# A change to a kernel

A Trainium2 kernel in raw Bass. Each change is traced through the code before it is run; then its result is given, and at the end why.

## The inputs

From the reference program:

~~~python
kernel_name = 'mk_xattn_ffn_d1_seqx_r4_ef2cb3'
~~~

The reference program's inputs, by name, type and shape:

~~~text
x: float32 [16, 256, 512]
fside_S2_0: float32 [256]
ctx_2048: float32 [16, 256, 512]
L0_xattn_k: float32 [32, 512]
L0_ffn_gate_w: float32 [64, 512]
L0_ffn_gate_up_proj: float32 [64, 512, 384]
L0_ffn_down_proj: float32 [64, 192, 512]
L0_ffn_shared_gate_w: float32 [384, 512]
L0_ffn_shared_up_w: float32 [384, 512]
L0_ffn_shared_down_w: float32 [512, 384]
~~~

## The kernel

This version passes the check below. Parts that the changes do not touch are left out, as marked.

~~~python
from contextlib import ExitStack
import numpy as np
import concourse.bass as bass
from concourse import mybir
F32 = mybir.dt.float32
F32R = mybir.dt.float32r
BF16 = mybir.dt.bfloat16
I32 = mybir.dt.int32
U32 = mybir.dt.uint32
ALU = mybir.AluOpType
ACT = mybir.ActivationFunctionType
AX = mybir.AxisListType
P = 128
B, D, L = 16, 256, 512
NH = 8
NT = D // NH
T = B * D
NC = L // P
E, K, CAP = 64, 6, 128
I = 192
# ... lines 21 to 39 stand in the diff
        def ps(name, banks=1):
# ... lines 41 to 63 stand in the diff
        cT = sb("cT", [P, 2, NC, P])
        split = sb("split", [P, 2 * 2 * NC * KVC], F32R)
        kv = split[:].rearrange("p (s a c n) -> p s a c n", s=2, a=2, c=NC)
        kvp = [ring[:, 3, 0:KVC], ring[:, 3, KVC:2 * KVC], ring[:, 0, SI * NC:]]
        kv3 = [ring[:, 1, SI * NC:], ring[:, 2, SI * NC:]]
        z = sb("z", [P, 4, 512])
        zz = [z[:, 2 * n:2 * n + 2, :].rearrange("p s n -> p (s n)") for n in range(2)]
        kin, kpad = z[0:NT, 0, :], zz[1][0:NT, 0:L + P]
# ... lines 72 to 78 stand in the diff
        st2, mv2, sd2, rs2, nb2 = sb("st2", [P, 6]), sb("mv2", [P, 2]), sb("sd2", [P, 1]), sb("rs2", [P, 1]), sb("nb2", [P, 1])
        m8 = sb("m8", [P, 8])
        sc = sb("sc", [P, E + 2])
# ... lines 82 to 101 stand in the diff
        at = 2 * (n_gu + n_d)
        xTs = split[:, at:at + 4 * L].rearrange("p (s a c n) -> p s a c n", s=2, a=2, c=NC)
        hTs = split[:, at + 4 * L:at + 4 * L + 4 * SI].rearrange("p (s a c n) -> p s a c n", s=2, a=2, c=SI // P)
        c_d = split[0:IH, 0:8 * L].rearrange("p (s a c n) -> p s a c n", s=2, a=2, c=2)
# ... lines 106 to 115 stand in the diff
        TA, TB, OT, DX = ps("TA"), ps("TB"), ps("OT"), ps("DX")
        DN = [OT, DX]
        k_in, consts_in, small_in = sem("k_in"), sem("consts_in"), sem("small_in")
        gate_w_in, sh_gu_in, sh_down_in = sem("gate_w_in"), sem("sh_gu_in"), sem("sh_down_in")
        dve_setup, k_turned, k_high, k_low, filters_out, pads_out = sem("dve_setup"), sem("k_turned"), sem("k_high"), sem("k_low"), sem("filters_out"), sem("pads_out")
        dve_turn, pool_turn = sem("dve_turn"), sem("pool_turn")
        w_ps, w_sb = sem("w_ps"), sem("w_sb")
        tile_in, filter_in, g_ready = [sem("tile_in0"), sem("tile_in1")], sem("filter_in"), sem("g_ready")
        skip_in = [sem("skip_in0"), sem("skip_in1")]
        ln1_mean, ln1_var, ln1_sd, ln1_rstd = sem("ln1_mean"), sem("ln1_var"), sem("ln1_sd"), sem("ln1_rstd")
        ln1_nb, ln2_nb, kvp_ready, kv_high = sem("ln1_nb"), sem("ln2_nb"), sem("kvp_ready"), sem("kv_high")
        skip_ready = sem("skip_ready")
        b_xT_lo, b_hT_lo, sh_lo = sem("b_xT_lo"), sem("b_hT_lo"), sem("sh_lo")
        v_ready, w_ready = sem("v_ready"), sem("w_ready")
        vT_ps, cT_ps, dx_ps, vT_sb, cT_sb = sem("vT_ps"), sem("cT_ps"), sem("dx_ps"), sem("vT_sb"), sem("cT_sb")
        kv_ready, conv_done, z_done, o_done = sem("kv_ready"), sem("conv_done"), sem("z_done"), sem("o_done")
        dc_ready, xr_ready, oT_ps, x1_ready = sem("dc_ready"), sem("xr_ready"), sem("oT_ps"), sem("x1_ready")
# ... lines 133 to 151 stand in the diff
        c_hid, c_hT_ps, c_hT_sb, c_down = sem("c_hid"), sem("c_hT_ps"), sem("c_hT_sb"), sem("c_down")
        c_hT_lo, c_d_high, c_d_low = sem("c_hT_lo"), sem("c_d_high"), sem("c_d_low")
        eo_ready, added = sem("eo_ready"), sem("added")
        def rows(dram, h):
            return dram.rearrange("(b h i) l -> h b i l", b=B, i=NH)[h]
        def landed(n, s, each):
            return (n - s) * (each // 2) + each
        def among(n, *numbers):
            return isinstance(n, int) and n in numbers
# ... lines 161 to 178 left out
        def _(sp):
            def load_rows(h, s):
                sp.dma_start(xt[:, s, :], rows(x_f, h)).then_inc(tile_in[s], 16)
                sp.dma_start(ct[:, s, :], rows(c_f, h)).then_inc(tile_in[s], 16)
            def load_filter(h):
                parts, whole = filters[h, 0, 0:L], filters[h, 2, L - P:L]
                sp.dma_start(gr[:], bass.AP(parts.tensor, parts.offset, [[1, P], [L + P, 2], [1, L]])).then_inc(filter_in, 16)
                sp.dma_start(gr0[:], bass.AP(whole.tensor, whole.offset, [[1, P], [1, P]])).then_inc(filter_in, 16)
            def load_skip(h, s):
                row = skip_v[h]
# ... lines 189 to 195 stand in the diff
            sp.wait_ge(k_high, 1)
            sp.wait_ge(k_low, 1)
            for part in range(2):
# ... lines 199 to 212 stand in the diff
                         sh_up.rearrange("(a p) l -> p a l", p=P)).then_inc(sh_gu_in, 16)
            sp.dma_start(ring[:, 2, 0:NC * SI].rearrange("p (a i) -> p a i", a=NC),
                         sh_down.rearrange("(a p) i -> p a i", p=P)).then_inc(sh_down_in, 16)
            def store(h, s):
# ... lines 217 to 223 stand in the diff
                load_skip(h, s)
# ... lines 225 to 241 left out
            def b_load_xn(t, s):
                if among(t, 0, 1):
                    sp.wait_ge(xT_ps, NT - 1 + t)
# ... lines 245 to 251 stand in the diff
            def b_store(t, s):
                sp.wait_ge(y_ready, t + 1)
                sp.dma_start(rows(out[0:T, :], t), y[:, s, :]).then_inc(y_out[s], 16)
# ... lines 255 to 259 left out
            def b_iteration(t, s, fetch_xn=True, fetch_x1=True, expert=None):
                if fetch_xn:
                    b_load_xn(t + 2, s)
                if expert is not None:
                    weights(sp, expert, expert)
                if not among(t, 0):
# ... lines 266 to 277 stand in the diff
            b_iteration(NT - 1, 1, fetch_xn=False, fetch_x1=False)
            b_store(NT - 1, 1)
            with sp.Fori(0, E // NW - 1) as i:
                for r in range(NW):
                    sp.wait_ge(c_down, i * NW + r + 1)
                    weights(sp, i * NW + r + NW, r)
        @block.tensor
        def _(pe):
            pe.wait_ge(consts_in, 16)
# ... lines 287 to 404 left out
            with pe.Fori(0, 13) as i:
                iteration(i * 2 + 3, 1)
                iteration(i * 2 + 4, 0)
            for h in range(NT - 3, NT):
# ... lines 409 to 425 stand in the diff
                    last = pe.transpose(TA[:, c * P:(c + 1) * P], xn[:, s, c * P:(c + 1) * P], ident)
                last.then_inc(b_xT_ps, 1)
            def b_half(t, s, g):
                for c in range(NC):
                    for a, b in ((0, 0), (0, 1), (1, 0)):
                        last = pe.matmul(Y[2 * s + g][:, 0:SI], xTs[:, s, a, c, :], sh_gu[:, b, c, g * SI:(g + 1) * SI],
                                         start=(c + a + b == 0), stop=(c == NC - 1 and a == 1))
                last.then_inc(up_ps if g else gate_ps, 1)
            def b_turn_hid(t, s):
                pe.wait_ge(b_hid, t + 1)
                if not among(t, 0):
                    pe.wait_ge(b_hT_lo, t)
                for a in range(n_up):
                    last = pe.transpose(TB[:, a * P:(a + 1) * P], hid[:, s, a * P:(a + 1) * P], ident)
                last.then_inc(b_hT_ps, 1)
            def b_out(t, s):
                pe.wait_ge(b_hT_lo, t + 1)
                for c in range(n_up):
                    for a, b in ((0, 0), (0, 1), (1, 0)):
                        last = pe.matmul(DN[s][:, :], hTs[:, s, a, c, :], sh_d[:, b, c, :],
                                         start=(c + a + b == 0), stop=(c == n_up - 1 and a == 1))
                last.then_inc(b_down, 1)
            def b_iteration(t, s, last=False):
                pe.wait_ge(b_xT_lo, t + 1)
                if not last:
                    b_turn(t + 1, 1 - s)
                pe.wait_ge(b_hid, t - 1)
                b_half(t, s, 0)
# ... lines 454 to 460 stand in the diff
            for n in range(4, 7):
# ... lines 462 to 483 left out
            b_turn_hid(0, 0)
# ... lines 485 to 497 stand in the diff
            def c_turn(e, s, g):
                pe.wait_ge(gathered[g], (e - g) * (16 // NG) + 16)
                for c in range(NC):
                    last = pe.transpose(TA[:, c * P:(c + 1) * P], xg[g][:, c * P:(c + 1) * P], ident)
                last.then_inc(c_xT_ps, 1)
# ... lines 503 to 521 left out
            def c_iteration(e, g, first=False, last=False):
                s, r = g % 2, g % NW
                pe.wait_ge(c_xT_sb, e + 1)
                if not last:
                    c_turn(e + 1, 1 - s, (g + 1) % NG)
                pe.wait_ge(weights_in[r], (e - r) * 8 + 32)
                if not (first or among(e, 1)):
                    pe.wait_ge(c_hid, e - 1)
                c_up(e, s, r, 0)
                if not first:
                    c_turn_hid(e - 1, 1 - s)
                c_up(e, s, r, 1)
                if not first:
                    if not among(e, 1, 2):
                        pe.wait_ge(eo_ready, e - 2)
                    c_out(e - 1, 1 - s)
# ... lines 538 to 551 left out
        def _(act):
# ... lines 553 to 604 left out
            def apply2(h, s):
                act.wait_ge(ln2_nb, h + 1)
                if not among(h, 0, 1):
                    act.wait_ge(xn_out[s], landed(h - 2, s, 16))
                act.activation(xn[:, s, :], x1[:, s, :], ACT.Identity, bias=nb2[:, 0:1], scale=rs2[:, 0:1]).then_inc(xn_ready, 1)
            def evacuate_xn(h, s):
# ... lines 611 to 613 left out
                act.activation(xT[:, s, :, :].rearrange("p c n -> p (c n)"), TA[:, :], ACT.Copy).then_inc(xT_sb, 1)
# ... lines 615 to 622 stand in the diff
                act.activation(mk, marked[:, 0:E], ACT.Relu, scale=1.0 / MARK).then_inc(mask_ready, 1)
            def shared_high(n):
# ... lines 625 to 630 left out
                act.activation(part[:, 0, :], bank, ACT.Copy).then_inc(w_sb, 1)
# ... lines 632 to 685 left out
            def b_gate(t, s):
# ... lines 687 to 689 left out
                act.activation(sg[:, s, :], Y[2 * s][:, 0:SI], ACT.Silu).then_inc(b_silu, 1)
            def b_evacuate_hid(t, s):
# ... lines 692 to 694 left out
                act.activation(hTs[:, s, 0, :, :].rearrange("p c n -> p (c n)"), TB[:, 0:SI], ACT.Copy).then_inc(b_hT_sb, 1)
            def b_iteration(t, s):
                if not among(t, NT - 1):
                    b_evacuate(t + 1, 1 - s)
# ... lines 699 to 707 stand in the diff
            b_evacuate(0, 0)
# ... lines 709 to 711 left out
            keep_scores(NT - 2)
# ... lines 713 to 738 stand in the diff
                b_iteration(i * 2 + 4, 0)
            b_iteration(NT - 1, 1)
            b_evacuate_hid(NT - 1, 1)
            def c_evacuate(e, s, first=False):
                act.wait_ge(c_xT_ps, e + 1)
# ... lines 744 to 747 left out
                act.activation(xT[:, s, :, :].rearrange("p c n -> p (c n)"), TA[:, :], ACT.Copy).then_inc(c_xT_sb, 1)
# ... lines 749 to 768 left out
            def c_iteration(e, r, last=False):
                s = r % 2
                if not last:
                    c_evacuate(e + 1, 1 - s, first=(among(e, 0)))
                if not among(e, 0):
                    c_evacuate_hid(e - 1, 1 - s)
                c_gate(e, s)
                c_down_high(e, r)
# ... lines 777 to 786 left out
        def _(pool):
            def product(h, s, c):
# ... lines 789 to 799 left out
                pool.tensor_tensor(to.rearrange("p (b j i) -> p b j i", i=NH, j=NH), a, d,
                                   ALU.mult).then_inc(kvp_ready, 1)
            def low_part(h, s, c):
# ... lines 803 to 806 left out
                pool.tensor_tensor(kv[:, s, 1, c, :], kvp[c], kv[:, s, 0, c, :].bitcast(F32),
                                   ALU.subtract).then_inc(kv_ready, 1)
            def v_ctx(h, s):
                pool.wait_ge(v_ready, h + 1)
# ... lines 811 to 824 stand in the diff
                low_part(h, s, 0)
                product(h, s, 2)
                low_part(h, s, 1)
# ... lines 828 to 835 stand in the diff
                tile(h, h % 2)
            with pool.Fori(0, 14) as i:
# ... lines 838 to 913 stand in the diff
                    dve.wait_ge(v_ready, h)
                dve.reciprocal(rs1[:], sd1[:]).then_inc(ln1_rstd, 1)
            def shift1(h):
                dve.wait_ge(ln1_rstd, h + 1)
                dve.tensor_scalar(nb1[:], mean1[:, 0:1], rs1[:, 0:1], None, ALU.mult).then_inc(ln1_nb, 1)
            def stats2(h, s):
                dve.wait_ge(x1_ready, h + 1)
                dve.bn_stats(st2[:], x1[:, s, :]).then_inc(ln2_stats, 1)
# ... lines 922 to 951 left out
            def add_x1(h, s):
# ... lines 953 to 956 left out
                dve.tensor_tensor(x1[:, s, :], OT[:, :], xr[:, s, :], ALU.add).then_inc(x1_ready, 1)
            def best_logit(h):
                dve.wait_ge(logit_ps, h + 1)
                dve.sem_inc(dve_turn, 1)
                dve.max(m8[:], DX[:, 0:E]).then_inc(max_ready, 1)
# ... lines 962 to 981 stand in the diff
            def experts_marked(h):
                dve.wait_ge(s6_ready, h + 1)
                if not among(h, 0):
                    dve.wait_ge(mask_ready, h)
                dve.sem_inc(dve_turn, 1)
                dve.match_replace(marked[:], s6[:], sc[:], MARK).then_inc(marked_ready, 1)
# ... lines 988 to 991 left out
            def iteration(h, s):
                prev, prev2 = not among(h, 0), not among(h, 0, 1)
# ... lines 994 to 1002 left out
                if prev2:
                    best_scores(h - 2)
                if nxt:
# ... lines 1006 to 1016 stand in the diff
                if prev:
# ... lines 1018 to 1020 left out
                if prev2:
# ... lines 1022 to 1043 left out
            for h in range(2):
                rstd1(h)
                shift1(h)
# ... lines 1047 to 1053 stand in the diff
            with dve.Fori(0, 13) as i:
                iteration(i * 2 + 3, 1)
# ... lines 1056 to 1085 stand in the diff
                                  xTs[:, s, 0, :, :].rearrange("p c n -> p (c n)").bitcast(F32), ALU.subtract).then_inc(b_xT_lo, 1)
            def b_hidden_low(t, s):
                dve.wait_ge(b_hT_sb, t + 1)
                dve.tensor_tensor(hTs[:, s, 1, :, :].rearrange("p c n -> p (c n)"), TB[:, 0:SI],
                                  hTs[:, s, 0, :, :].rearrange("p c n -> p (c n)").bitcast(F32), ALU.subtract).then_inc(b_hT_lo, 1)
            def b_hidden(t, s):
                dve.wait_ge(b_silu, t + 1)
                dve.wait_ge(up_ps, t + 1)
                if not among(t, 0, 1):
                    dve.wait_ge(b_hT_ps, t - 1)
                dve.tensor_tensor(hid[:, s, :], Y[2 * s + 1][:, 0:SI], sg[:, s, :], ALU.mult).then_inc(b_hid, 1)
            def b_result(t, s):
# ... lines 1098 to 1101 left out
                dve.tensor_tensor(y[:, s, :], DN[s][:, :], xr[:, s, :], ALU.add).then_inc(y_ready, 1)
# ... lines 1103 to 1109 left out
            shared_low(7)
# ... lines 1111 to 1119 stand in the diff
            experts_marked(NT - 2)
            shared_low(8)
# ... lines 1122 to 1185 stand in the diff
                    dve.wait_ge(b_hT_ps, NT)
# ... lines 1187 to 1200 stand in the diff
                                  hTs[0:IH, s, 0, 0:2, :].rearrange("p c n -> p (c n)").bitcast(F32), ALU.subtract).then_inc(c_hT_lo, 1)
            def c_down_low(e, r):
                s = r % 2
# ... lines 1204 to 1236 stand in the diff
    from concourse import mybir as _mybir
# ... lines 1238 to 1249 left out
~~~

## The check

Each version is built for the chip and then run in the instruction-level simulator with its race detector on. The run must end, and the outputs must be finite and agree with the reference within bounds. A version can fail by a data race, a semaphore race, a deadlock, NaN or inf, wrong values, a read of memory that it has not written, or a refusal by the build. The simulator fills memory that was never written with NaN and refuses most reads of bytes that still belong to an earlier tile. The race detector takes semaphore waits and drains, with what follows from them, as order. Queue order serves between TensorE's matmuls and transposes, except in the row-tile case below; on another engine it does not order a compute instruction's write after an earlier compute instruction's read, whatever the distance. It also counts as data races, when nothing orders them, two engines on one PSUM bank and 32-partition quadrant, reads included; two matmuls from different row tiles of one tiling mode into one bank and quadrant; and two Pool instructions in which different Q7 cores both read or both write the same 16 partitions, the cores being counted from each operand's start partition. A wait on an engine's compute instruction covers its earlier compute instructions. Most reads of SBUF or PSUM bytes last written under another tensor's name are refused, padding included.

## Change 1, to the kernel above

~~~diff
--- before.py
+++ after.py
@@ -21,19 +21,20 @@
 SI = 2 * I
 IH = I // 2
 KVC = B * NH * NH
+NF = CAP // 8
+MOVE_AT = NF + 2
 EPS = 1e-5
 FLOOR = -87.3
 OTHER, MARK = 1.0, 2.0
+LP = L + E
 NW = 4
 NG = 8
 NY = 4
-NP = 4
 def build(nc, x, skip, ctx_in, k, gate_w, gate_up, down, sh_gate, sh_up, sh_down,
-          c_sq, c_iota, c_rec, c_table, out):
-    xn_rows = nc.dram_tensor("xn_rows", [T + CAP, L], F32, kind="Internal").ap()
+          c_sq, c_order, c_slot, out):
+    xn_rows = nc.dram_tensor("xn_rows", [T + CAP, LP], F32, kind="Internal").ap()
     x1_rows = nc.dram_tensor("x1_rows", [T, L], F32, kind="Internal").ap()
     filters = nc.dram_tensor("filters", [NT, 3, L + P], F32, kind="Internal").ap()
-    table = nc.dram_tensor("table", [CAP * E, 2], F32, kind="Internal").ap()
     with ExitStack() as stack:
         def sb(name, shape, dt=F32):
             return stack.enter_context(nc.sbuf_tensor(name, shape, dt))
@@ -41,23 +42,22 @@
             return stack.enter_context(nc.psum_tensor(name, [P, banks * 512], F32))
         def sem(name):
             return stack.enter_context(nc.semaphore(name))
-        sq = sb("sq", [P, 5, P])
+        sq = sb("sq", [P, 2, P])
         ident, same_b = sq[:, 0, :], sq[:, 1, :]
-        sq16 = sb("sq16", [P, 3, P], BF16)
-        iota = sb("iota", [P, E])
+        ident16 = sb("ident16", [P, P], BF16)
+        slot_c = sb("slot_c", [P, 1])
         eps = sb("eps", [P, 1])
-        zeros = sb("zeros", [P, L])
+        zeros = sb("zeros", [P, LP])
         gate_in = sb("gate_in", [E, L])
         gateT = sb("gateT", [P, NC, E])
         ring = sb("ring", [P, NW, NC * SI + 2 * L])
-        xt = sb("xt", [P, 2, L])
-        ct = sb("ct", [P, 2, L])
+        stage = sb("stage", [P, NG, LP])
+        xt, ct, v, x1 = (stage[:, 2 * n:2 * n + 2, 0:L] for n in range(4))
         gr = sb("gr", [P, 2, L])
         gr0 = sb("gr0", [P, P])
         toep = sb("toep", [P, 2, 2, L], F32R)
         toep0 = sb("toep0", [P, 2, P])
         skip_c = sb("skip_c", [P, 2, 1])
-        v = sb("v", [P, 2, L])
         w = sb("w", [P, 2, L])
         skip_b = sb("skip_b", [P, 2, P])
         vT = sb("vT", [P, 2, NC, P])
@@ -72,7 +72,6 @@
         kparts = [kv[0:NT, 0, part, NC - 1, 0:L + P] for part in range(2)]
         o = sb("o", [P, 2, NC, P])
         xr = sb("xr", [P, 2, L])
-        x1 = sb("x1", [P, 2, L])
         xn = sb("xn", [P, 2, L])
         xT = sb("xT", [P, 2, NC, P])
         mean1, var1, sd1, rs1, nb1 = sb("mean1", [P, 1]), sb("var1", [P, 1]), sb("sd1", [P, 1]), sb("rs1", [P, 1]), sb("nb1", [P, 1])
@@ -82,20 +81,11 @@
         s6 = sb("s6", [P, 8])
         marked = sb("marked", [P, E + 2])
         s8 = sb("s8", [P, 8])
-        i8 = sb("i8", [P, 8], U32)
         sc_all = sb("sc_all", [P, NT, E])
-        s8_all = sb("s8_all", [P, NT, 8])
-        idx_all = sb("idx_all", [P, NT, K])
         mask = sb("mask", [P, NT, E], BF16)
-        pre = sb("pre", [P, NT + 1, E], BF16)
         sums, rinv = sb("sums", [P, NT]), sb("rinv", [P, NT])
-        rec = sb("rec", [P, NT, K, 2])
-        pk = sb("pk", [P, K])
-        slot = sb("slot", [P, NP, K], I32)
-        recs = sb("recs", [P, NP, K, 2])
-        tbl = sb("tbl", [P, E, 2])
+        tok = sb("tok", [P, E])
         idx_i = sb("idx_i", [P, E], I32)
-        idx_g, idx_a = sb("idx_g", [P, NG], I32), sb("idx_a", [P, NY], I32)
         n_gu, n_d = NC * 2 * SI, SI // P * L
         sh_gu = split[:, 0:2 * n_gu].rearrange("p (a c n) -> p a c n", a=2, c=NC)
         sh_d = split[:, 2 * n_gu:2 * (n_gu + n_d)].rearrange("p (a c n) -> p a c n", a=2, c=SI // P)
@@ -106,10 +96,9 @@
         sg = vT[:].rearrange("p s c n -> p s (c n)")[:, :, 0:SI]
         hid = cT[:].rearrange("p s c n -> p s (c n)")[:, :, 0:SI]
         y = o[:].rearrange("p s c n -> p s (c n)")
-        pos = z[:].rearrange("p s (t e) -> p (s t) e", e=E)
-        prod = w[:, 0, 0:K * E].rearrange("p (k e) -> p k e", e=E)
-        onehot = w[:, 1, 0:K * E].rearrange("p (k e) -> p k e", e=E)
-        xg = [buf[:, s, :] for buf in (xt, ct, v, x1) for s in range(2)]
+        place = z[:].rearrange("p s n -> p (s n)")
+        firsts, both, chosen = w[:, 1, 0:CAP], w[0:E, 1, 0:2 * CAP], w[0:E, 0, 0:CAP]
+        xg = [stage[:, g, :] for g in range(NG)]
         eo = [y[:, 0, :], y[:, 1, :], w[:, 0, :], w[:, 1, :]]
         YY = [ps(f"Y{n}", 2) for n in range(2)]
         Y = [YY[n // 2][:, n % 2 * 512:(n % 2 + 1) * 512] for n in range(4)]
@@ -133,19 +122,19 @@
         ln2_stats, ln2_mv, ln2_sd, ln2_rstd = sem("ln2_stats"), sem("ln2_mv"), sem("ln2_sd"), sem("ln2_rstd")
         xn_ready, xT_ps, xT_sb, logit_ps = sem("xn_ready"), sem("xT_ps"), sem("xT_sb"), sem("logit_ps")
         x1_out, xn_out = [sem("x1_out0"), sem("x1_out1")], [sem("xn_out0"), sem("xn_out1")]
-        max_ready, sc_ready, s8_ready, i8_ready = sem("max_ready"), sem("sc_ready"), sem("s8_ready"), sem("i8_ready")
-        sc_kept, idx_ready, s6_ready, b_onehot = sem("sc_kept"), sem("idx_ready"), sem("s6_ready"), sem("b_onehot")
-        sc_setup, marked_ready = sem("sc_setup"), sem("marked_ready")
-        mask_ready, pre_ready = sem("mask_ready"), sem("pre_ready")
-        pos_ps, pos_sb, exp_ready = sem("pos_ps"), sem("pos_sb"), sem("exp_ready")
-        sums_ready, rinv_ready, rec_ready = sem("sums_ready"), sem("rinv_ready"), sem("rec_ready")
-        prod_ready, pk_ready, slot_ready = sem("prod_ready"), sem("pk_ready"), sem("slot_ready")
-        placed = [sem(f"placed{r}") for r in range(NP)]
+        max_ready, sc_ready, s8_ready = sem("max_ready"), sem("sc_ready"), sem("s8_ready")
+        sc_kept, s6_ready = sem("sc_kept"), sem("s6_ready")
+        sc_setup, marked_ready, mask_ready = sem("sc_setup"), sem("marked_ready"), sem("mask_ready")
+        exp_ready, sums_ready, rinv_ready = sem("exp_ready"), sem("sums_ready"), sem("rinv_ready")
+        prob_ready, prob_out, order_in = sem("prob_ready"), sem("prob_out"), sem("order_in")
+        place_ps, place_sb, first_ready, first_cut = sem("place_ps"), sem("place_sb"), sem("first_ready"), sem("first_cut")
+        half_in, chosen_ready, chosen_cut, chosen_ps = sem("half_in"), sem("chosen_ready"), sem("chosen_cut"), sem("chosen_ps")
+        pad_ready, tok_ready = sem("pad_ready"), sem("tok_ready")
         b_xn_in, b_x1_in = [sem("b_xn_in0"), sem("b_xn_in1")], [sem("b_x1_in0"), sem("b_x1_in1")]
         b_xT_ps, b_xT_sb, gate_ps, up_ps = sem("b_xT_ps"), sem("b_xT_sb"), sem("gate_ps"), sem("up_ps")
         b_silu, b_hid, b_hT_ps, b_hT_sb, b_down = sem("b_silu"), sem("b_hid"), sem("b_hT_ps"), sem("b_hT_sb"), sem("b_down")
         y_ready, y_out = sem("y_ready"), [sem("y_out0"), sem("y_out1")]
-        table_in, idx_i_ready, idx_g_ready, idx_a_ready = sem("table_in"), sem("idx_i_ready"), sem("idx_g_ready"), sem("idx_a_ready")
+        idx_ready = sem("idx_ready")
         weights_in = [sem(f"weights_in{r}") for r in range(NW)]
         gathered = [sem(f"gathered{r}") for r in range(NG)]
         c_xT_ps, c_xT_sb, c_gu, c_silu = sem("c_xT_ps"), sem("c_xT_sb"), sem("c_gu"), sem("c_silu")
@@ -189,7 +178,7 @@
                 sp.dma_start(skip_c[:, s, :], bass.AP(row.tensor, row.offset, [[0, B], [1, NH], [1, 1]])).then_inc(skip_in[s], 16)
             sp.dma_start(kin, k).then_inc(k_in, 16)
             load_rows(0, 0)
-            sp.dma_start(sq[:, 0:4, :], c_sq).then_inc(consts_in, 16)
+            sp.dma_start(sq[:], c_sq).then_inc(consts_in, 16)
             sp.dma_start(gate_in[:], gate_w).then_inc(gate_w_in, 16)
             load_skip(0, 0)
             load_skip(1, 1)
@@ -199,14 +188,12 @@
                 sp.dma_start(filters[:, part, :], kparts[part].bitcast(F32)).then_inc(filters_out, 16)
             sp.dma_start(filters[:, 2, :], kpad).then_inc(filters_out, 16)
             load_rows(1, 1)
-            sp.dma_start(iota[:], c_iota).then_inc(small_in, 16)
+            sp.dma_start(slot_c[:], c_slot).then_inc(small_in, 16)
             sp.wait_ge(filters_out, 48)
             load_filter(0)
-            sp.dma_start(rec[:].rearrange("p t k c -> p (t k c)"), c_rec).then_inc(small_in, 16)
             sp.wait_ge(dve_setup, 3)
-            sp.dma_start(table, c_table).then_inc(pads_out, 16)
             sp.dma_start(xn_rows[T:T + CAP, :], zeros[:]).then_inc(pads_out, 16)
-            sp.dma_start(out[T:T + CAP, :], zeros[:]).then_inc(pads_out, 16)
+            sp.dma_start(out[T:T + CAP, :], zeros[:, 0:L]).then_inc(pads_out, 16)
             sp.dma_start(ring[:, 0, 0:n_up * L].rearrange("p (a l) -> p a l", a=n_up),
                          sh_gate.rearrange("(a p) l -> p a l", p=P)).then_inc(sh_gu_in, 16)
             sp.dma_start(ring[:, 1, 0:n_up * L].rearrange("p (a l) -> p a l", a=n_up),
@@ -217,7 +204,7 @@
                 sp.wait_ge(x1_ready, h + 1)
                 sp.dma_start(rows(x1_rows, h), x1[:, s, :]).then_inc(x1_out[s], 16)
                 sp.wait_ge(xn_ready, h + 1)
-                sp.dma_start(rows(xn_rows[0:T, :], h), xn[:, s, :]).then_inc(xn_out[s], 16)
+                sp.dma_start(rows(xn_rows[0:T, 0:L], h), xn[:, s, :]).then_inc(xn_out[s], 16)
             def load_tile(h, s):
                 sp.wait_ge(xr_ready, h - 1)
                 load_rows(h, s)
@@ -245,7 +232,7 @@
                     sp.wait_ge(xn_out[s], NT // 2 * 16)
                 else:
                     sp.wait_ge(b_xT_ps, t - 1)
-                sp.dma_start(xn[:, s, :], rows(xn_rows[0:T, :], t)).then_inc(b_xn_in[s], 16)
+                sp.dma_start(xn[:, s, :], rows(xn_rows[0:T, 0:L], t)).then_inc(b_xn_in[s], 16)
             def b_load_x1(t, s):
                 sp.wait_ge(x1_out[s], landed(t, s, 16))
                 sp.dma_start(xr[:, s, :], rows(x1_rows, t)).then_inc(b_x1_in[s], 16)
@@ -266,12 +253,26 @@
                     b_store(t - 1, 1 - s)
                     if fetch_x1:
                         b_load_x1(t + 1, 1 - s)
+            sp.wait_ge(z_done, NC * NT)
+            sp.wait_ge(o_done, NC * NT)
+            sp.dma_start(place, c_order).then_inc(order_in, 16)
             b_iteration(0, 0)
             b_iteration(1, 1)
+            sp.wait_ge(prob_ready, 1)
+            for b in range(B):
+                sp.dma_start(xn_rows[b * D:(b + 1) * D, L:].rearrange("(h j) e -> j h e", j=NH),
+                             sc_all[b * NH:(b + 1) * NH, :, :]).then_inc(prob_out, 16)
             sp.wait_ge(sh_lo, n_turn)
             for t in range(2, 2 + NW):
                 b_iteration(t, t % 2, expert=t - 2)
-            with sp.Fori((2 + NW) // 2, NT // 2 - 1) as i:
+            with sp.Fori((2 + NW) // 2, MOVE_AT // 2) as i:
+                b_iteration(i * 2, 0)
+                b_iteration(i * 2 + 1, 1)
+            b_iteration(MOVE_AT, 0)
+            b_iteration(MOVE_AT + 1, 1)
+            sp.wait_ge(first_ready, NF)
+            sp.dma_start(both[:, CAP:], firsts[E:2 * E, :]).then_inc(half_in, 16)
+            with sp.Fori(MOVE_AT // 2 + 1, NT // 2 - 1) as i:
                 b_iteration(i * 2, 0)
                 b_iteration(i * 2 + 1, 1)
             b_iteration(NT - 2, 0, fetch_xn=False)
@@ -409,17 +410,20 @@
                 iteration(h, h % 2)
             def places(g):
                 if g == 0:
-                    pe.wait_ge(pre_ready, NT)
-                    pe.wait_ge(dve_setup, 6)
+                    pe.wait_ge(mask_ready, NT)
+                    pe.wait_ge(dve_setup, 4)
                     pe.wait_ge(x1_ready, NT)
                     pe.wait_ge(sc_ready, NT)
                 elif g >= 2:
-                    pe.wait_ge(pos_sb, g - 1)
-                t8 = slice(8 * g, 8 * g + 8)
-                pe.matmul(DN[g % 2][:, :], sq16[:, 0, :], pre[:, t8, :], start=True, stop=False)
-                pe.matmul(DN[g % 2][:, :], sq16[:, 1, :], mask[:, t8, :], start=False, stop=False)
-                pe.matmul(DN[g % 2][:, :], sq16[:, 2, :], pre[:, NT:NT + 1, :].to_broadcast([P, 8, E]),
-                          start=False, stop=True).then_inc(pos_ps, 1)
+                    pe.wait_ge(place_sb, g - 1)
+                for n in range(4):
+                    m = g * 4 + n
+                    last = pe.matmul(DN[g % 2][:, n * P:(n + 1) * P], mask[:, 2 * m:2 * m + 2, :], ident16[:],
+                                     start=True, stop=True)
+                last.then_inc(place_ps, 1)
+            def turn_chosen():
+                pe.wait_ge(chosen_ready, NF)
+                pe.transpose(TB[:, SI:SI + E], chosen, ident[0:E, 0:E]).then_inc(chosen_ps, 1)
             def b_turn(t, s):
                 pe.wait_ge(b_xn_in[s], landed(t, s, 16))
                 for c in range(NC):
@@ -454,7 +458,7 @@
                 b_turn_hid(t - 1, 1 - s)
                 b_half(t, s, 1)
                 if among(t, 2):
-                    pe.wait_ge(pos_sb, 4)
+                    pe.wait_ge(place_sb, 4)
                 else:
                     pe.wait_ge(y_ready, t - 2)
                 b_out(t - 1, 1 - s)
@@ -485,13 +489,15 @@
             pe.wait_ge(sh_lo, n_turn)
             b_half(1, 1, 1)
             places(3)
-            pe.wait_ge(pos_sb, 3)
+            pe.wait_ge(place_sb, 3)
             b_out(0, 0)
             b_iteration(2, 0)
-            with pe.Fori(0, 14) as i:
+            with pe.Fori(0, 13) as i:
                 b_iteration(i * 2 + 3, 1)
                 b_iteration(i * 2 + 4, 0)
-            b_iteration(NT - 1, 1, last=True)
+            turn_chosen()
+            for t in range(NT - 3, NT):
+                b_iteration(t, t % 2, last=(t == NT - 1))
             b_turn_hid(NT - 1, 1)
             pe.wait_ge(y_ready, NT - 2)
             b_out(NT - 1, 1)
@@ -615,8 +621,6 @@
             def keep_scores(h):
                 act.wait_ge(sc_ready, h + 1)
                 act.activation(sc_all[:, bass.ds(h, 1), :].rearrange("p a e -> p (a e)"), sc[:, 0:E], ACT.Copy).then_inc(sc_kept, 1)
-                act.wait_ge(s8_ready, h + 1)
-                act.activation(s8_all[:, bass.ds(h, 1), :].rearrange("p a e -> p (a e)"), s8[:], ACT.Copy).then_inc(sc_kept, 1)
             def experts_mask(h):
                 act.wait_ge(marked_ready, h + 1)
                 mk = mask[:, bass.ds(h, 1), :].rearrange("p a e -> p (a e)")
@@ -699,9 +703,6 @@
                 b_gate(t, s)
                 if not among(t, 0):
                     b_evacuate_hid(t - 1, 1 - s)
-            def places_out(g):
-                act.wait_ge(pos_ps, g + 1)
-                act.activation(pos[:, 8 * g:8 * g + 8, :].rearrange("p t e -> p (t e)"), DN[g % 2][:, :], ACT.Copy).then_inc(pos_sb, 1)
             for n in range(3, 7):
                 shared_high(n)
             act.wait_ge(conv_done, NC * NT)
@@ -713,26 +714,20 @@
             shared_high(8)
             evacuate_xn(NT - 1, 1)
             experts_mask(NT - 2)
-            act.wait_ge(sc_kept, 2 * NT - 2)
+            act.wait_ge(sc_kept, NT - 1)
             most, last = sc_all[:, 0:NT - 1, :], sc_all[:, NT - 1:NT, :]
             act.activation(most, most, ACT.Exp).then_inc(exp_ready, 1)
             b_evacuate(1, 1)
             shared_high(9)
             keep_scores(NT - 1)
             experts_mask(NT - 1)
-            act.wait_ge(sc_kept, 2 * NT)
+            act.wait_ge(sc_kept, NT)
             act.activation(last, last, ACT.Exp).then_inc(exp_ready, 1)
-            act.activation(s8_all[:].rearrange("p t e -> p (t e)"), s8_all[:].rearrange("p t e -> p (t e)"), ACT.Exp).then_inc(exp_ready, 1)
-            act.wait_ge(o_done, NC * NT)
-            places_out(0)
             b_gate(0, 0)
             shared_high(10)
-            places_out(1)
             b_evacuate(2, 0)
             b_evacuate_hid(0, 0)
-            places_out(2)
             b_gate(1, 1)
-            places_out(3)
             b_iteration(2, 0)
             with act.Fori(0, 14) as i:
                 b_iteration(i * 2 + 3, 1)
@@ -811,14 +806,6 @@
                 if not among(h, 0, 1):
                     pool.wait_ge(dx_ps, h - 1)
                 pool.tensor_tensor(w[:, s, :], v[:, s, :], ct[:, s, :], ALU.mult).then_inc(w_ready, 1)
-            def experts_counted(h):
-                pool.wait_ge(mask_ready, h + 1)
-                if among(h, 0):
-                    pool.wait_ge(dve_setup, 4)
-                else:
-                    pool.wait_ge(pre_ready, h)
-                pool.tensor_tensor(pre[:, bass.ds(h + 1, 1), :], pre[:, bass.ds(h, 1), :], mask[:, bass.ds(h, 1), :],
-                                   ALU.add).then_inc(pre_ready, 1)
             def tile(h, s):
                 product(h, s, 0)
                 product(h, s, 1)
@@ -828,8 +815,6 @@
                 product(h, s, 3)
                 if not among(h, NT - 1):
                     v_ctx(h + 1, 1 - s)
-                if not among(h, 0, 1, 2):
-                    experts_counted(h - 3)
                 low_part(h, s, 2)
             v_ctx(0, 0)
             for h in range(3):
@@ -838,76 +823,47 @@
                 tile(i * 2 + 3, 1)
                 tile(i * 2 + 4, 0)
             tile(NT - 1, 1)
-            for h in range(NT - 3, NT):
-                experts_counted(h)
-            pool.wait_ge(pads_out, 48)
-            def scatter(t, r):
-                pool.wait_ge(slot_ready, t * 2 + 2)
-                pool.sem_inc(pool_turn, 1)
-                for c in range(K):
-                    pool.indirect_dma_start(
-                        out=table, out_offset=bass.IndirectOffsetOnAxis(ap=slot[:, r, c:c + 1], axis=0),
-                        in_=recs[:, r, c, :], in_offset=None, bounds_check=CAP * E - 1, oob_is_err=False,
-                    ).then_inc(placed[r], 16)
-            with pool.Fori(0, NT // NP) as i:
-                for r in range(NP):
-                    scatter(i * NP + r, r)
-            def fetch(e, r):
-                pool.tensor_copy(idx_g[:, r:r + 1], idx_i[:, bass.ds(e, 1)]).then_inc(idx_g_ready, 1)
-                pool.wait_ge(idx_g_ready, e + 1)
-                if not among(e, *range(NG)):
-                    pool.wait_ge(c_xT_ps, e - NG + 1)
+            pool.wait_ge(pads_out, 32)
+            def fetch(e):
+                r = e % NG
+                if e >= NG:
+                    pool.wait_ge(eo_ready, e - NG + 1)
                 pool.sem_inc(pool_turn, 1)
                 pool.indirect_dma_start(out=xg[r], out_offset=None, in_=xn_rows,
-                                        in_offset=bass.IndirectOffsetOnAxis(ap=idx_g[:, r:r + 1], axis=0),
+                                        in_offset=bass.IndirectOffsetOnAxis(ap=idx_i[:, e:e + 1], axis=0),
                                         ).then_inc(gathered[r], 16)
-            def add(e, r):
-                pool.tensor_copy(idx_a[:, r:r + 1], idx_i[:, bass.ds(e, 1)]).then_inc(idx_a_ready, 1)
-                pool.wait_ge(idx_a_ready, e + 1)
+            def add(e):
                 pool.wait_ge(eo_ready, e + 1)
-                if not among(e, 0):
+                if e:
                     pool.wait_ge(added, e * 16)
                 pool.sem_inc(pool_turn, 1)
-                pool.indirect_dma_start(out=out, out_offset=bass.IndirectOffsetOnAxis(ap=idx_a[:, r:r + 1], axis=0),
-                                        in_=eo[r], in_offset=None, compute_op=ALU.add).then_inc(added, 16)
-            for r in range(NP):
-                pool.wait_ge(placed[r], NT // NP * K * 16)
-            pool.dma_start(tbl[:].rearrange("p e c -> p (e c)"),
-                           table.rearrange("(p e) c -> p (e c)", e=E)).then_inc(table_in, 16)
-            pool.wait_ge(table_in, 16)
-            pool.tensor_copy(idx_i[:], tbl[:, :, 0]).then_inc(idx_i_ready, 1)
-            pool.wait_ge(idx_i_ready, 1)
+                pool.indirect_dma_start(out=out, out_offset=bass.IndirectOffsetOnAxis(ap=idx_i[:, e:e + 1], axis=0),
+                                        in_=eo[e % NY], in_offset=None, compute_op=ALU.add).then_inc(added, 16)
             for s in range(2):
                 pool.wait_ge(xn_out[s], NT // 2 * 16)
+            pool.wait_ge(prob_out, B * 16)
+            pool.wait_ge(idx_ready, 1)
             for e in range(NG - 1):
-                fetch(e, e)
+                fetch(e)
             for s in range(2):
                 pool.wait_ge(y_out[s], NT // 2 * 16)
-            for e in range(NG):
-                fetch(e + NG - 1, (e + NG - 1) % NG)
-                add(e, e % NY)
-            with pool.Fori(1, E // NG - 1) as i:
-                for n in range(NG):
-                    fetch(i * NG + n + NG - 1, (n + NG - 1) % NG)
-                    add(i * NG + n, n % NY)
-            for e in range(E - NG, E):
+            for e in range(E):
                 if e + NG - 1 < E:
-                    fetch(e + NG - 1, (e + NG - 1) % NG)
-                add(e, e % NY)
+                    fetch(e + NG - 1)
+                add(e)
             pool.wait_ge(added, E * 16)
         @block.vector
         def _(dve):
             dve.memset(kpad[:, L:], 0.0).then_inc(dve_setup, 1)
             dve.memset(eps[:], EPS).then_inc(dve_setup, 1)
             dve.memset(zeros[:], 0.0).then_inc(dve_setup, 1)
-            dve.memset(pre[:, 0, :], 0.0).then_inc(dve_setup, 1)
             dve.wait_ge(dve_setup, 1)
             dve.wait_ge(k_high, 1)
             dve.tensor_tensor(kparts[1], kpad, kparts[0].bitcast(F32), ALU.subtract).then_inc(k_low, 1)
             dve.memset(sc[:, E:], OTHER).then_inc(sc_setup, 1)
             dve.memset(s6[:, K:], OTHER).then_inc(sc_setup, 1)
             dve.wait_ge(consts_in, 16)
-            dve.tensor_copy(sq16[:].rearrange("p a n -> p (a n)"), sq[:, 1:4, :].rearrange("p a n -> p (a n)")).then_inc(dve_setup, 2)
+            dve.tensor_copy(ident16[:], ident).then_inc(dve_setup, 1)
             def rstd1(h):
                 dve.wait_ge(ln1_sd, h + 1)
                 if not among(h, 0):
@@ -962,20 +918,12 @@
             def scores(h):
                 dve.wait_ge(max_ready, h + 1)
                 if not among(h, 0):
-                    dve.wait_ge(sc_kept, h * 2)
+                    dve.wait_ge(sc_kept, h)
                 dve.tensor_scalar(sc[:, 0:E], DX[:, 0:E], m8[:, 0:1], FLOOR, ALU.subtract, ALU.max).then_inc(sc_ready, 1)
             def best_scores(h):
                 dve.wait_ge(sc_ready, h + 1)
                 dve.sem_inc(dve_turn, 1)
                 dve.max(s8[:], sc[:, 0:E]).then_inc(s8_ready, 1)
-            def best_experts(h):
-                dve.wait_ge(s8_ready, h + 1)
-                dve.sem_inc(dve_turn, 1)
-                dve.max_index(i8[:], s8[:], sc[:, 0:E]).then_inc(i8_ready, 1)
-            def experts_kept(h):
-                dve.wait_ge(i8_ready, h + 1)
-                idx = idx_all[:, bass.ds(h, 1), :].rearrange("p a k -> p (a k)")
-                dve.tensor_copy(idx, i8[:, 0:K]).then_inc(idx_ready, 1)
             def six_scores(h):
                 dve.wait_ge(s8_ready, h + 1)
                 dve.tensor_copy(s6[:, 0:K], s8[:, 0:K]).then_inc(s6_ready, 1)
@@ -1006,11 +954,7 @@
                     skip_term(h + 1, 1 - s)
                 else:
                     shared_low(0)
-                if prev2:
-                    best_experts(h - 2)
                 total(h, s, 0)
-                if prev2:
-                    experts_kept(h - 2)
                 times(h, s, 1)
                 if prev2:
                     six_scores(h - 2)
@@ -1047,7 +991,7 @@
                 if h == 0:
                     skip_term(0, 0)
                     residual(0, 0)
-            dve.wait_ge(small_in, 32)
+            dve.wait_ge(small_in, 16)
             dve.wait_ge(sc_setup, 2)
             for h in range(3):
                 iteration(h, h % 2)
@@ -1056,30 +1000,42 @@
                 iteration(i * 2 + 4, 0)
             for h in range(NT - 3, NT):
                 iteration(h, h % 2)
-            def place_onehot(t):
-                idx = idx_all[:, bass.ds(t, 1), :].rearrange("p a k -> p (a k)")
-                dve.tensor_tensor(onehot, iota[:].unsqueeze(1).to_broadcast([P, K, E]), idx.unsqueeze(2).to_broadcast([P, K, E]),
-                                  ALU.is_equal).then_inc(b_onehot, 1)
-            def place_product(t):
-                dve.wait_ge(b_onehot, t + 1)
-                dve.tensor_tensor(prod, onehot,
-                                  pos[:, bass.ds(t, 1), :].to_broadcast([P, K, E]), ALU.mult).then_inc(prod_ready, 1)
-            def place_sum(t):
-                dve.wait_ge(prod_ready, t + 1)
-                dve.tensor_reduce(pk[:], prod, AX.X, ALU.add).then_inc(pk_ready, 1)
-            def place_records(t, r):
-                dve.wait_ge(pk_ready, t + 1)
-                if not among(t, *range(NP)):
-                    dve.wait_ge(placed[r], (t - r) * (K * 16 // NP))
-                dve.scalar_tensor_tensor(slot[:, r, :], pk[:], float(E), idx_all[:, bass.ds(t, 1), :].rearrange("p a k -> p (a k)"),
-                                         ALU.mult, ALU.add).then_inc(slot_ready, 1)
-                dve.tensor_copy(recs[:, r, :, :].rearrange("p k c -> p (k c)"),
-                                rec[:, bass.ds(t, 1), :, :].rearrange("p a k c -> p (a k c)")).then_inc(slot_ready, 1)
-            def place(t, r):
-                place_onehot(t)
-                place_product(t)
-                place_sum(t)
-                place_records(t, r)
+            def order_places(g):
+                dve.wait_ge(place_ps, g + 1)
+                if g == 0:
+                    dve.wait_ge(order_in, 16)
+                dve.tensor_tensor(place[:, g * 512:(g + 1) * 512], place[:, g * 512:(g + 1) * 512], DN[g % 2][:, :],
+                                  ALU.mult).then_inc(place_sb, 1)
+            def first_best(n):
+                if n == 0:
+                    dve.wait_ge(place_sb, 4)
+                else:
+                    dve.wait_ge(first_cut, n)
+                dve.sem_inc(dve_turn, 1)
+                dve.max(firsts[:, n * 8:(n + 1) * 8], place).then_inc(first_ready, 1)
+            def first_out(n):
+                dve.wait_ge(first_ready, n + 1)
+                dve.sem_inc(dve_turn, 1)
+                dve.match_replace(place, firsts[:, n * 8:(n + 1) * 8], place, 0.0).then_inc(first_cut, 1)
+            def chosen_best(n):
+                if n == 0:
+                    dve.wait_ge(first_ready, NF)
+                    dve.wait_ge(half_in, 16)
+                else:
+                    dve.wait_ge(chosen_cut, n)
+                dve.sem_inc(dve_turn, 1)
+                dve.max(chosen[:, n * 8:(n + 1) * 8], both).then_inc(chosen_ready, 1)
+            def chosen_out(n):
+                dve.wait_ge(chosen_ready, n + 1)
+                dve.sem_inc(dve_turn, 1)
+                dve.match_replace(both, chosen[:, n * 8:(n + 1) * 8], both, 0.0).then_inc(chosen_cut, 1)
+            def tokens():
+                dve.wait_ge(chosen_ps, 1)
+                dve.tensor_scalar(tok[:], TB[:, SI:SI + E], 0.0, slot_c[:, 0:1], ALU.is_equal, ALU.mult).then_inc(pad_ready, 1)
+                dve.wait_ge(pad_ready, 1)
+                dve.tensor_tensor(tok[:], tok[:], TB[:, SI:SI + E], ALU.subtract).then_inc(tok_ready, 1)
+                dve.wait_ge(tok_ready, 1)
+                dve.tensor_scalar(idx_i[:], tok[:], float(T), None, ALU.add).then_inc(idx_ready, 1)
             def b_rows_low(t, s):
                 dve.wait_ge(b_xT_sb, t + 1)
                 dve.tensor_tensor(xTs[:, s, 1, :, :].rearrange("p c n -> p (c n)"), TA[:, :],
@@ -1111,9 +1067,7 @@
             add_x1(NT - 1, 1)
             best_scores(NT - 2)
             stats2(NT - 1, 1)
-            best_experts(NT - 2)
             mean2(NT - 1)
-            experts_kept(NT - 2)
             rstd2(NT - 1)
             six_scores(NT - 2)
             shift2(NT - 1)
@@ -1122,64 +1076,52 @@
             best_logit(NT - 1)
             scores(NT - 1)
             best_scores(NT - 1)
-            best_experts(NT - 1)
-            experts_kept(NT - 1)
             six_scores(NT - 1)
             experts_marked(NT - 1)
             b_rows_low(1, 1)
             shared_low(9)
-            dve.wait_ge(exp_ready, 3)
+            dve.wait_ge(exp_ready, 2)
             dve.tensor_reduce(sums[:], sc_all[:], AX.X, ALU.add).then_inc(sums_ready, 1)
             dve.wait_ge(sums_ready, 1)
             dve.reciprocal(rinv[:], sums[:]).then_inc(rinv_ready, 1)
-            place_onehot(0)
+            order_places(0)
+            b_hidden(0, 0)
+            order_places(1)
             dve.wait_ge(rinv_ready, 1)
-            dve.tensor_tensor(rec[:, :, :, 1], s8_all[:, :, 0:K], rinv[:].unsqueeze(2).to_broadcast([P, NT, K]),
-                              ALU.mult).then_inc(rec_ready, 1)
-            dve.wait_ge(pos_sb, 1)
-            place_product(0)
-            b_hidden(0, 0)
+            dve.tensor_tensor(sc_all[:], sc_all[:], rinv[:].unsqueeze(2).to_broadcast([P, NT, E]),
+                              ALU.mult).then_inc(prob_ready, 1)
             shared_low(10)
-            place_sum(0)
-            dve.wait_ge(rec_ready, 1)
-            place_records(0, 0)
             b_rows_low(2, 0)
-            place_onehot(1)
+            order_places(2)
             b_hidden_low(0, 0)
-            place_product(1)
+            order_places(3)
             b_hidden(1, 1)
-            place_sum(1)
             b_result(0, 0)
-            place_records(1, 1)
-            dve.wait_ge(pos_sb, 4)
-            def b_iteration(t, s, r, ahead=2):
-                n = t + ahead
-                to_place = not among(t, NT - 2, NT - 1)
+            def b_iteration(t, s, first=None):
                 if not among(t, NT - 1):
                     b_rows_low(t + 1, 1 - s)
-                if to_place:
-                    place_onehot(n)
+                if first is not None:
+                    first_best(first)
                 b_hidden_low(t - 1, 1 - s)
-                if to_place:
-                    place_product(n)
                 b_hidden(t, s)
-                if to_place:
-                    place_sum(n)
+                if first is not None and not among(first, NF - 1):
+                    first_out(first)
                 b_result(t - 1, 1 - s)
-                if to_place:
-                    place_records(n, r)
-            b_iteration(2, 0, 2, ahead=0)
-            place(3, 3)
-            b_iteration(3, 1, 0, ahead=1)
-            place(5, 1)
-            with dve.Fori(1, NT // NP - 1) as i:
-                for r in range(NP):
-                    b_iteration(i * NP + r, r % 2, (r + 2) % NP)
-            for t in range(NT - NP, NT):
-                b_iteration(t, t % 2, (t + 2) % NP)
+            for n in range(NF):
+                b_iteration(n + 2, n % 2, n)
+            b_iteration(MOVE_AT, 0)
+            b_iteration(MOVE_AT + 1, 1)
+            for t in range(MOVE_AT + 2, NT):
+                b_iteration(t, t % 2)
+                if t == NT - 3:
+                    tokens()
+                for n in range((t - MOVE_AT - 2) * 2, (t - MOVE_AT - 2) * 2 + 2):
+                    if n < NF:
+                        chosen_best(n)
+                    if n < NF - 1:
+                        chosen_out(n)
             b_hidden_low(NT - 1, 1)
             b_result(NT - 1, 1)
-            dve.wait_ge(table_in, 16)
             def c_hidden(e, s):
                 dve.wait_ge(c_silu, e + 1)
                 if among(e, 0):
@@ -1187,14 +1129,14 @@
                 elif not among(e, 1):
                     dve.wait_ge(c_hT_ps, e - 1)
                 dve.tensor_tensor(hid[:, s, 0:I], Y[s][:, I:2 * I], sg[:, s, 0:I], ALU.mult).then_inc(c_hid, 1)
-            def c_result(e, r):
-                s = r % 2
+            def c_result(e, g):
+                s, r = g % 2, g % NY
                 dve.wait_ge(c_down, e + 1)
                 if among(e, 0, 1):
                     dve.wait_ge(y_out[s], NT // 2 * 16)
                 elif not among(e, *range(NY)):
                     dve.wait_ge(added, (e - NY + 1) * 16)
-                dve.tensor_scalar(eo[r], DN[s][:, :], tbl[:, bass.ds(e, 1), 1], None, ALU.mult).then_inc(eo_ready, 1)
+                dve.tensor_scalar(eo[r], DN[s][:, :], xg[g][:, bass.ds(e + L, 1)], None, ALU.mult).then_inc(eo_ready, 1)
             def c_hidden_low(e, s):
                 dve.wait_ge(c_hT_sb, e + 1)
                 dve.tensor_tensor(hTs[0:IH, s, 1, 0:2, :].rearrange("p c n -> p (c n)"), TB[0:IH, 0:2 * P],
@@ -1204,33 +1146,30 @@
                 dve.wait_ge(c_d_high, e + 1)
                 dve.tensor_tensor(c_d[:, s, 1, :, :].rearrange("p c n -> p (c n)"), ring[0:IH, r, NC * SI:],
                                   c_d[:, s, 0, :, :].rearrange("p c n -> p (c n)").bitcast(F32), ALU.subtract).then_inc(c_d_low, 1)
-            def c_iteration(e, r):
+            def c_iteration(e, g):
                 if not among(e, 0):
-                    c_hidden_low(e - 1, (r - 1) % 2)
-                c_hidden(e, r % 2)
-                c_down_low(e, r)
+                    c_hidden_low(e - 1, (g - 1) % 2)
+                c_hidden(e, g % 2)
+                c_down_low(e, g % NW)
                 if not among(e, 0):
-                    c_result(e - 1, (r - 1) % NY)
-            for e in range(2 * NY):
-                c_iteration(e, e % NY)
-            with dve.Fori(2, E // NY) as i:
-                for r in range(NY):
-                    c_iteration(i * NY + r, r)
+                    c_result(e - 1, (g - 1) % NG)
+            for e in range(NG):
+                c_iteration(e, e)
+            with dve.Fori(1, E // NG) as i:
+                for g in range(NG):
+                    c_iteration(i * NG + g, g)
             c_hidden_low(E - 1, 1)
-            c_result(E - 1, (E - 1) % NY)
+            c_result(E - 1, (E - 1) % NG)
 _INS = ['x', 'fside_S2_0', 'ctx_2048', 'L0_xattn_k', 'L0_ffn_gate_w', 'L0_ffn_gate_up_proj', 'L0_ffn_down_proj',
         'L0_ffn_shared_gate_w', 'L0_ffn_shared_up_w', 'L0_ffn_shared_down_w']
 def constants():
     p = np.arange(P)
     b, j = p // NH, p % NH
-    sq = np.stack([np.eye(P), b[:, None] == b[None], (b[:, None] == b[None]) & (j[:, None] < j[None]),
-                   b[:, None] < b[None]], 1).astype(np.float32)
-    iota = np.tile(np.arange(E, dtype=np.float32), (P, 1))
-    rec = np.zeros((P, NT, K, 2), np.float32)
-    rec[..., 0] = (b * D + j)[:, None, None] + NH * np.arange(NT)[None, :, None]
-    table = np.zeros((CAP, E, 2), np.float32)
-    table[..., 0] = T + np.arange(CAP)[:, None]
-    return {"sq": sq, "iota": iota, "rec": rec.reshape(P, -1), "table": table.reshape(CAP * E, 2)}
+    sq = np.stack([np.eye(P), b[:, None] == b[None]], 1).astype(np.float32)
+    tile = np.arange(NT).reshape(1, NT // 2, 2).transpose(2, 0, 1)[:, :, :, None]
+    order = T - ((b * D + j)[None, None, None, :] + NH * tile)
+    order = np.broadcast_to(order.reshape(2, 1, T // 2), (2, E, T // 2)).astype(np.float32)
+    return {"sq": sq, "order": order.reshape(P, T // 2), "slot": np.arange(P, dtype=np.float32).reshape(P, 1)}
 def kernel(**inputs):
     import numpy as _np
     import concourse.bacc as _bacc
~~~

### Trace

**1. Hunks in order.**
- Constants: NF = 16, MOVE_AT = 18, LP = 576. The DRAM `table` goes, and `xn_rows` widens to 576 columns.
- SBUF: `sq` shrinks to 2 planes. `ident16`, `slot_c`, `stage` (holding xt, ct, v, x1) and `tok` appear. The record buffers go.
- Aliases: `place` on z; `firsts`, `both`, `chosen` on w; `xg` on whole `stage` rows.
- Semaphores are renamed for the new search.
- SP: `c_order` load, `prob_out` stores, `half_in` move, pads reduced to two.
- PE: `places` becomes transposing matmuls into DN. `turn_chosen` writes `TB[:, SI:SI+E]`.
- ACT: `places_out` and the s8 copies go; the `sc_kept` counts halve.
- Pool: counting and scatter go; `fetch` and `add` index `idx_i` directly.
- DVE: `order_places`, `first_*`, `chosen_*` and `tokens` appear. `c_result` scales by a column of `xg`.
- Host constants: `order` and `slot`.

**2. Setup counts.** DVE increments `dve_setup` for kpad, eps, zeros and `ident16`, which makes 4. PE waits for 4 and SP for 3. `pads_out` receives two DMAs, 32, and Pool waits for 32. `small_in` receives one, 16, and DVE waits for 16. `sc_kept` now rises once per tile, so `scores(h)` waiting for h and ACT waiting for 31 and then 32 agree.

**3. Does `order` match the matmul layout?** For m = 4g+n, the stationary operand `mask[:, 2*m:2*m+2, :]` has 128 columns (s, e), and multiplying by the identity gives partition s·64+e, column p. `place` column m·128+p therefore belongs to tile 2m+s. The host array `tile` has shape (2, 1, 16, 1) with value 2m+s, and the entry is T minus the token, from 1 to 4096, exact in fp32. The product is nonzero only where the expert is chosen, and the largest value is the earliest token. The layout agrees.

**4. Is z free for the order load?** SP waits `z_done` and `o_done` at NC·NT before `sp.dma_start(place, c_order)`. `order_places(0)` waits `order_in` 16, and the later groups follow on the same queue after that wait. The DN banks: g = 0 waits `x1_ready` and `sc_ready` at 32, g ≥ 2 waits `place_sb` g−1, `b_out(0, 0)` on DN[0] waits `place_sb` 3, and `b_out(1, 1)` at t = 2 waits 4. Every DN hand-over has its wait.

**5. First search.** n = 0 runs at t = 2 and n = 15 at t = 17. `first_best(n)` waits `first_cut` n, and `first_out(n)` waits `first_ready` n+1. The last `first_out` is skipped, as nothing needs it. SP waits `first_ready` 16 after its iteration 19, then copies 64 partitions × 128 columns into `both[:, CAP:]`. `chosen_best(0)` waits `half_in` 16. Could SP hang there? DVE reaches n = 15 at t = 17, which needs nothing SP issues after that wait. No cycle appears.

**6. Second search.** For t = 20..27, n = (t−20)·2 and the next, so n = 15 falls at t = 27. `chosen_ready` reaches 16 at the end of DVE iteration 27.

**7. `turn_chosen` writing TB.** PE's loop of 13 trips covers t = 3..28, then `turn_chosen()` runs before t = 29. Can the earlier readers of TB still be active? PE iteration 28 ended with `b_out(27, 1)`, whose `pe.wait_ge(b_hT_lo, t + 1)` asks for 28, that is, `b_hidden_low(27)` done. That one had waited `b_hT_sb` 28 from ACT. Both readers have finished, so the write is ordered. Columns 384..447 are outside the `b_turn_hid` columns 0..383. The PSUM page says a clear touches bits and not data, so the values survive `b_turn_hid(28)`.

**8. `tokens` reading TB.** DVE calls it after `b_iteration(29, 1)`. It waits `chosen_ps` 1, then reads `TB[:, SI:SI+E]` in two instructions, on all 128 partitions. What may PE write in TB at that time?
- `b_turn_hid(28)`: `b_hidden_low(28)` in DVE iteration 29 waited `b_hT_sb` 29, after that transpose. Ordered.
- `b_turn_hid(29)`, in PE iteration 30: its waits are `pe.wait_ge(b_hid, t + 1)`, that is 30, and `b_hT_lo` 29. The value 30 of `b_hid` comes from `b_hidden(29, 1)`, and 29 of `b_hT_lo` from `b_hidden_low(28)`. Both lie inside DVE iteration 29, before `tokens()`.

Do other waits hold PE back? Iteration 30 opens with `b_xT_lo` 31, supplied by `b_rows_low(30)` at the start of DVE iteration 29. `b_turn(31)` waits only for the xn load. Next come `b_hid` 29 and `b_half(30, 0, 0)`, and then `b_turn_hid(29)` directly. `y_ready` 28 is waited only after that, and it comes from before `tokens` anyway.

SP's xn load for t = 31 depends on `b_xT_ps`, and SP's earlier stores wait `y_ready` values of earlier results. Nothing of `pad_ready`, `tok_ready` or `idx_ready` reaches PE before this point: `idx_ready` is waited only by Pool, for gathers used in the later phase.

In the other direction, neither `tokens` nor DVE ahead of it waits for anything that PE issues in iteration 30, so it does not follow `b_turn_hid(29)` either.

**9. What this means.** PE's transposes into `TB[:, 0:384]` and DVE's reads of `TB[:, 384:448]` share one bank and all four quadrants, with no order between them. Disjoint columns do not help: the Trainium skill's PSUM page says access must be guarded by bank and quadrant, not by address. ACT's `b_evacuate_hid(29)`, which follows that transpose, also reads the bank while `tokens` may be reading, and reads against reads count.

**10. Remaining places.** `prob_out` writes columns 512 onward of `xn_rows`, disjoint from the xn reloads in 0..511. Pool waits 256 on it before gathering, and the zero pads cover all 576 columns. Empty places in `tokens` give slot p, so index T+p stays below T+CAP. `chosen` and `both` are overwritten by eo[2] and eo[3] only after DVE's `chosen_ps` wait, and `chosen_ps` follows `chosen_ready` 16, so the searches' last reads are covered. `fetch` reuses a stage slot after `eo_ready` e−7, hence after `c_result` has read its scale. These close.

**11. Weighing.** The arithmetic and the counts hold, and no deadlock or refused operand appears. The TB sharing in `tokens` against `b_turn_hid(29)` has no ordering wait on any printed line, and `b_iteration`, `b_turn` and `b_turn_hid` on PE are printed whole. The forecast is a data race on PSUM bank TB.

Verdict before the run: it fails with a data race (chance of passing: 6 in 100).

### Result

The version failed with a data race.

~~~text
PsumBankConflict: PSUM bank conflict (core 0): DVE READ(TB) and the earlier PE WRITE(TB) both use PSUM bank 5, partitions 0-31, and nothing orders them: the earlier instruction is PE instruction #3732 and engine DVE is only synchronized with PE instructions through #3713.
Prior Instruction I-1744 :  PE Matmult out=[dt.float32@TB_set+256:[[512, 128], [1, 128]]] in=[dt.float32@sq_set:[[256, 128], [1, 128]], dt.float32@cT_set+768:[[1024, 128], [1, 128]]] start_tensor_calc=True stop_tensor_calc=True is_transpose=True tile_size=(128, 128) tile_position=(0, 0)  update:S[b_hT_ps]++1
Current Instruction I-5140 : DVE TensorScalarPtr wait:S[chosen_ps]>=1 out=[dt.float32@tok_set:[[64, 128], [1, 64]]] in=[dt.float32@TB_set+384:[[512, 128], [1, 64]], 0, dt.float32@slot_c_set:[[1, 128], [1, 1]]] op0=AluOpType.is_equal reverse0=False op1=AluOpType.mult reverse1=False apply_transpose=False is_tensor_scalar_addr=False is_scalar_tensor_tensor=False is_tensor_tensor_scan=False negate_second_output=False  update:S[pad_ready]++1
~~~

## Trying a fix

Step 8 found this fault. PE #3732 is `b_turn_hid(29)`'s last transpose, `TB_set+256` from `cT_set+768`; DVE's first `tokens` read, `TB_set+384`, is synchronized only through PE #3713. PE needs `tok_ready` 1 before that transpose; ACT's read through `b_hT_ps` then follows too.

~~~diff
--- before.py
+++ after.py
@@ -498,4 +498,6 @@
             turn_chosen()
             for t in range(NT - 3, NT):
+                if t == NT - 2:
+                    pe.wait_ge(tok_ready, 1)
                 b_iteration(t, t % 2, last=(t == NT - 1))
             b_turn_hid(NT - 1, 1)
~~~

`tok_ready` comes from the second of the two TB reads and covers the first, so PE iteration 30 writes TB only afterwards. DVE iteration 29 and `tokens` need `b_down` 29, `up_ps` 30 and `b_xT_ps` 31, all issued by PE iteration 29, and `chosen_ps` from before it, so no cycle appears. The remaining risk is a later fault in the expert phase or the widened gathers that this one hid; the recount of their waits found none. Chance of passing: 85 in 100.

The patched version passed the check.

The run confirms that `tok_ready` 1 before PE iteration 30 removes the conflict without a deadlock; the patched version was not run on a chip. The patch cures the fault with more order than needed: it also holds back `b_turn(31, 1)` and `b_half(30, 0, 0)`, which write TA and Y. A wait in front of `b_turn_hid(29, 1)` would keep that overlap. ACT's `b_hT_ps` wait and the `b_down` 29 and `b_xT_ps` 31 needs rest on left-out lines.

## Why change 1 failed

The deciding rule, in the message and the Trainium skill's PSUM page, is bank and quadrant, so disjoint columns do not help. Before the change there was no `tokens`: in this phase the last printed DVE read of TB for each tile was `b_hidden_low`, and the `b_hT_lo` wait in `b_turn_hid` covered it. By that page an overlap on the chip raises `PSUM_COLLISION` and can corrupt the read; how often the two would overlap there was not measured.

The trace in hindsight. Steps 8 and 9 decided it: the first found both waits of `b_turn_hid(29, 1)` met before `tokens()`, the second applied the bank-and-quadrant rule.

The recounts hold: PE loop t = 3..28, the search ending at t = 27, `prob_out` 16 × 16 = 256, `y_ready` 28 from DVE iteration 28. In step 9 the further pair with ACT's `b_evacuate_hid(29, 1)` rests on a body partly left out, and the message does not test it. In the patched version that read likely follows `b_turn_hid(29, 1)`, hence `tok_ready`. The passing run supports the closures in steps 2 to 6 and 10 for the simulator.

To carry over. When a new reader is put into spare columns of a PSUM bank that a pipeline keeps rewriting, find the accesses by other engines, reads included, to the same quadrants of that bank. Each has to be ordered before or after the new read. For the next one, check that a wait that holds it back, its own or an earlier one on its path, is met only after the new read, and not by something earlier in the same iteration.
